# DLRM-style forward: embedding lookup, pairwise feature dots, three-layer top network

A Trainium2 kernel in raw Bass, and a series of changes to it. Each change is traced through the code, then its result is given.

For 512 samples the kernel builds 32 embeddings each: most tables are fetched by `pool` with indirect DMAs and transposed on `pe`, while the `PICK` smallest tables are looked up by multiplying table chunks with one-hot matrices. `act` splits each small table into a rounded `high` part and `dve` makes the remainder `low`; the two engines share the one-hots, which sit in a ring of `HOT` = 16 slots. `pe` accumulates the picks in the banks of `two_ps`, `act` copies them into `emb`, and groups of 64 samples then go through dot products whose results are rearranged through DRAM into `pairs`. Three matmul layers, the first two with ReLU, follow, reusing the same PSUM banks. Every crossing between engines is ordered by counted semaphores such as `picked_done`, `pick_emb_ready`, `emb_ready` and `h1_dve`.

## The inputs

The reference program's inputs, by name, type and shape:

~~~text
dense_ctx: float32 [512, 16]
ids: int32 [512, 32]
tbl_0: float32 [1000, 128]
tbl_1: float32 [1250, 128]
tbl_2: float32 [1250, 128]
tbl_3: float32 [125000, 128]
tbl_4: float32 [12500, 128]
tbl_5: float32 [1000, 128]
tbl_6: float32 [12500, 128]
tbl_7: float32 [12500, 128]
tbl_8: float32 [12500, 128]
tbl_9: float32 [12500, 128]
tbl_10: float32 [1250, 128]
tbl_11: float32 [1000, 128]
tbl_12: float32 [1000, 128]
tbl_13: float32 [1000, 128]
tbl_14: float32 [1250, 128]
tbl_15: float32 [12500, 128]
tbl_16: float32 [1250, 128]
tbl_17: float32 [1250, 128]
tbl_18: float32 [1250, 128]
tbl_19: float32 [12500, 128]
tbl_20: float32 [12500, 128]
tbl_21: float32 [1000, 128]
tbl_22: float32 [1000, 128]
tbl_23: float32 [1000, 128]
tbl_24: float32 [1250, 128]
tbl_25: float32 [1250, 128]
tbl_26: float32 [1000, 128]
tbl_27: float32 [1000, 128]
tbl_28: float32 [1000, 128]
tbl_29: float32 [1250, 128]
tbl_30: float32 [1250, 128]
tbl_31: float32 [1250, 128]
W_top1: float32 [512, 512]
b_top1: float32 [512]
W_top2: float32 [512, 256]
b_top2: float32 [256]
W_top3: float32 [256, 1]
~~~

## The kernel

This version passes the check below.

~~~python
import concourse.bass as bass
from concourse import mybir
from contextlib import ExitStack
P = 128
B, F, D = 512, 32, 128
ROWS = [1000, 1250, 1250, 125000, 12500, 1000, 12500, 12500, 12500, 12500, 1250, 1000, 1000, 1000,
        1250, 12500, 1250, 1250, 1250, 12500, 12500, 1000, 1000, 1000, 1250, 1250, 1000, 1000,
        1000, 1250, 1250, 1250]
PICK = 13
PICKED = sorted(range(F), key=lambda f: (ROWS[f], f))[:PICK]
GATHERED = [f for f in range(F) if f not in PICKED]
SLOTS = GATHERED + PICKED
GF = len(GATHERED)
KR = [-(-ROWS[f] // P) for f in PICKED]
KRMAX = max(KR)
CHUNK0 = [sum(KR[:t]) for t in range(PICK + 1)]
STEPS = sorted(set(KR))
PIECE = 2
PIECES0 = KR[0] // PIECE
LOW_CUT, HOT_CUT = [4, 4, 2], [3]
def cut(k, sizes):
    at = [0]
    while at[-1] < k:
        at.append(min(k, at[-1] + sizes[min(len(at), len(sizes)) - 1]))
    return list(zip(at[:-1], at[1:]))
LOWS = [cut(KR[0], [PIECE])] + [cut(k, LOW_CUT) for k in KR[1:]]
LOW0 = [sum(len(p) for p in LOWS[:t]) for t in range(PICK + 1)]
BY_ACT = [0, 2, 2, 2, 2, 2, 2, 2, 2, 2, 2, 3, 4]
TWOS = -(-PICK // 2)
ACT0 = [sum(BY_ACT[:t]) for t in range(PICK + 1)]
GRP, BLK = 64, 128
GROUPS, BLOCKS = B // GRP, B // BLK
TB, SUB = 4, 32
MORE = GF - 4 * TB
BANKS = 1 + BLK // SUB
NB = BLOCKS * BANKS
TILES = [TB if k % BANKS else MORE for k in range(NB)]
TILE0 = [sum(TILES[:k]) for k in range(NB + 1)]
TURNED = PICK - 1
TABLES_HELD, IDS_HELD, HOT, AWAY, ROWS_HELD = 3, 4, 16, 8, 4
CTX = 16
PAIR_K = 16
PC = F * PAIR_K // P
H1, H2 = 512, 256
N1, N2 = H1 // P, H2 // P
PARTS = [(0, 2), (2, 3), (3, 4)]
def build(nc, row_ids, pick_ids, tables, picked, context, w1, w2, small, y):
    f32, f32r, i32, i16 = mybir.dt.float32, mybir.dt.float32r, mybir.dt.int32, mybir.dt.int16
    ALU = mybir.AluOpType
    ACT = mybir.ActivationFunctionType
    ctx = ExitStack()
    with ctx:
        def sb(name, shape, dt):
            return ctx.enter_context(nc.sbuf_tensor(name, shape, dt))
        def pb(name):
            return ctx.enter_context(nc.psum_tensor(name, [P, B], f32))
        def sem(name):
            return ctx.enter_context(nc.semaphore(name))
        ident = sb("ident", [P, P], f32)
        id_sb = sb("id_sb", [P, 2, TILE0[NB]], i32)
        row_no = sb("row_no", [P, TILE0[NB]], i32)
        rows = sb("rows", [P, ROWS_HELD, TB, D], f32)
        emb = sb("emb", [P, B, F], f32)
        own_row_i = sb("own_row_i", [P, len(STEPS), KRMAX], i32)
        less_row = sb("less_row", [P, len(STEPS), KRMAX], f32)
        pick_id = sb("pick_id", [P, IDS_HELD, B], i16)
        home = sb("home", [P, 2, 2 * F, BLK // 4], f32)
        table = home[:, :, :, :].rearrange("p i c g -> p (i c g)")[:, 0:TABLES_HELD * KRMAX * D].rearrange(
            "p (t n) -> p t n", t=TABLES_HELD)
        high = sb("high", [P, TABLES_HELD, KRMAX * D], f32r)
        low = sb("low", [P, TABLES_HELD, KRMAX * D], f32r)
        onehot = sb("onehot", [P, HOT, B], f32r)
        away = sb("away", [P, AWAY, B], mybir.dt.float16)
        dot_sb = home
        pairs = sb("pairs", [P, BLOCKS, 4, PC, BLK // 4], f32)
        w1_sb = sb("w1_sb", [P, PC, H1], f32)
        w2_sb = sb("w2_sb", [P, N1, H2], f32)
        small_sb = sb("small_sb", [P, N1 + 2 * N2], f32)
        h1 = sb("h1", [P, N1, B], f32)
        h2 = sb("h2", [P, N2, B], f32)
        y_row = sb("y_row", [1, B], f32)
        b1 = small_sb[:, 0:N1]
        b2 = small_sb[:, N1:N1 + N2]
        w3 = small_sb[:, N1 + N2:N1 + 2 * N2]
        turn_ps = [pb(f"turn_ps{i}") for i in range(2)]
        free_ps = [pb(f"free_ps{i}") for i in range(2)]
        two_ps = [ctx.enter_context(nc.psum_tensor(f"two_ps{i}", [P, 2, B], f32)) for i in range(2)]
        pick_ps = [two_ps[(TWOS - 1) % 2][:, i, :] for i in range(2)]
        dot_ps = [free_ps, [two_ps[TWOS % 2][:, i, :] for i in range(2)]]
        own_ps = dot_ps[0][0][:, 0:len(STEPS) * KRMAX].rearrange("p (i k) -> p i k", k=KRMAX)
        h1_ps = [[pick_ps[r % 2][:, BLK * n:BLK * (n + 1)] for n in range(N1)] for r in range(BLOCKS - 1)]
        h1_ps += [[bank[:, 0:BLK] for bank in (turn_ps[0], turn_ps[1], dot_ps[0][1], dot_ps[1][0])]]
        h2_ps = [[dot_ps[0][0][:, 2 * BLK * n:2 * BLK * (n + 1)] for n in range(N2)],
                 [pick_ps[1][:, BLK * n:BLK * (n + 1)] for n in range(N2)],
                 [bank[:, 0:BLK] for bank in (dot_ps[1][1], dot_ps[0][0])]]
        y_ps = [pick_ps[0][0:1, 0:2 * BLK], pick_ps[0][0:1, 2 * BLK:3 * BLK], pick_ps[1][0:1, 0:BLK]]
        last_dot_ps = [dot_ps[1][1], dot_ps[0][1]]
        LAST = BLOCKS - 1
        dot_out = [nc.dram_tensor(f"dot_out{r}", (4, F * (F + 1), BLK // 4), f32).ap() for r in range(BLOCKS)]
        row_ids_in = sem("row_ids_in")
        pick_ids_in = [sem(f"pick_ids_in{t}") for t in range(PICK)]
        piece_in = [sem(f"piece_in{j}") for j in range(PIECES0)]
        table_in = [sem(f"table_in{t}") for t in range(PICK)]
        context_in = sem("context_in")
        weights_in = sem("weights_in")
        rows_in = [sem(f"rows_in{i}") for i in range(ROWS_HELD)]
        stored = sem("stored")
        ident_ready = sem("ident_ready")
        own_rows_made = sem("own_rows_made")
        own_row_ready = sem("own_row_ready")
        less_row_ready = sem("less_row_ready")
        row_no_ready = sem("row_no_ready")
        high_ready = sem("high_ready")
        low_ready = sem("low_ready")
        onehot_dve = sem("onehot_dve")
        away_ready = sem("away_ready")
        onehot_act = sem("onehot_act")
        picked_done = sem("picked_done")
        pick_emb_ready = sem("pick_emb_ready")
        turned = sem("turned")
        emb_ready = sem("emb_ready")
        last_emb_dve = sem("last_emb_dve")
        dots = sem("dots")
        dots_act = sem("dots_act")
        dots_dve = sem("dots_dve")
        dots_stored = [sem(f"dots_stored{r}") for r in range(BLOCKS)]
        pairs_in = [sem(f"pairs_in{r}") for r in range(BLOCKS)]
        h1_done = sem("h1_done")
        h1_act = sem("h1_act")
        h1_dve = sem("h1_dve")
        h2_done = sem("h2_done")
        h2_act = sem("h2_act")
        h2_dve = sem("h2_dve")
        y_done = sem("y_done")
        y_copied = sem("y_copied")
        def width(t):
            return KR[t] * D
        def by_dve(t):
            return CHUNK0[t] - ACT0[t]
        def samples(part):
            r0, r1 = PARTS[part]
            return slice(BLK * r0, BLK * r1)
        def copy_dots(copy, grp, j):
            at = GRP // 4 * (grp % 2) + GRP // 8 * j
            return copy(dot_sb[:, grp // 2 % 2, :, at:at + GRP // 8],
                        dot_ps[grp % 2][j][:, :].rearrange("p (g c) -> p c g", c=2 * F))
        def dots_store(queue, r, s):
            queue.dma_start(dot_out[r][s, 0:F * F, :].rearrange("(a j) g -> a j g", j=F),
                            dot_sb[32 * s:32 * s + 32, r % 2, F * (s % 2):F * (s % 2) + F, :]
                            ).then_inc(dots_stored[r], 16)
        def pairs_load(queue, r, q):
            skewed = dot_out[r].rearrange("s (a x) g -> a s x g", x=F + 1)
            queue.dma_start(pairs[32 * q:32 * q + 32, r, :, :, :].rearrange("a s c g -> a s (c g)"),
                            skewed[:, :, 1 + PC * q:1 + PC * (q + 1), :].rearrange("a s c g -> a s (c g)")
                            ).then_inc(pairs_in[r], 16)
        def copy_last_emb(copy, half):
            out = emb[:, B - SUB:B, 8 * half:8 * half + 8].rearrange("p b (i f) -> p i b f", i=TB // 2)
            return copy(out, turn_ps[(NB - 1 + half) % 2][:, 0:2 * P].rearrange("p (i b f) -> p i b f", i=TB // 2, f=4))
        def copy_last_dots(copy, half):
            at = BLK // 4 - GRP // 8 + GRP // 16 * half
            return copy(dot_sb[:, LAST % 2, :, at:at + GRP // 16],
                        last_dot_ps[half][:, 0:B // 2].rearrange("p (g c) -> p c g", c=2 * F))
        block = ctx.enter_context(nc.Block())
        @block.sync
        def _(sp):
            def ids_load(t):
                if t >= IDS_HELD:
                    sp.wait_ge(onehot_dve, by_dve(t - IDS_HELD + 1))
                    sp.wait_ge(away_ready, ACT0[t - IDS_HELD + 1])
                sp.dma_start(pick_id[:, t % IDS_HELD, :],
                             pick_ids[t:t + 1, :].broadcast_to([P, B])).then_inc(pick_ids_in[t], 16)
            def table_load(t):
                if t >= TABLES_HELD:
                    sp.wait_ge(low_ready, LOW0[t - TABLES_HELD + 1])
                sp.dma_start(table[:, t % TABLES_HELD, 0:width(t)],
                             picked[P * CHUNK0[t]:P * CHUNK0[t + 1], :].rearrange("(p k) d -> p (k d)", k=KR[t])
                             ).then_inc(table_in[t], 16)
            sp.dma_start(id_sb[:, :, :], row_ids).then_inc(row_ids_in, 16)
            ids_load(0)
            first = picked[0:P * KR[0], :].rearrange("(p k) d -> p (k d)", k=KR[0])
            n = PIECE * D
            for j in range(PIECES0):
                sp.dma_start(table[:, 0, n * j:n * (j + 1)], first[:, n * j:n * (j + 1)]).then_inc(piece_in[j], 16)
            for t in range(1, PICK):
                ids_load(t)
                table_load(t)
            for r in range(BLOCKS):
                sp.dma_start(dot_out[r][:, F * F:F * F + CTX, :], context[r]).then_inc(context_in, 16)
            sp.dma_start(small_sb[:, :], small).then_inc(weights_in, 16)
            for c in (0, 2):
                sp.dma_start(w1_sb[:, c:c + 2, :], w1[:, c:c + 2, :]).then_inc(weights_in, 16)
            sp.dma_start(w2_sb[:, :, :], w2.rearrange("(c p) n -> p c n", p=P)).then_inc(weights_in, 16)
            sp.wait_ge(context_in, 16 * BLOCKS)
            def block_out(r):
                sp.wait_ge(dots_act, 2 * r + 2 + (r == LAST))
                sp.wait_ge(dots_dve, 2 * r + 2)
                for s in mine(r):
                    dots_store(sp, r, s)
            def block_in(r):
                sp.wait_ge(dots_stored[r], 64)
                for q in mine(r):
                    pairs_load(sp, r, q)
            def mine(r):
                return range(4 if r == 2 else 2)
            block_out(0)
            block_in(0)
            block_out(1)
            block_in(1)
            block_out(2)
            block_in(2)
            block_out(LAST)
            block_in(LAST)
            sp.wait_ge(y_copied, 2)
            sp.dma_start(y.rearrange("b o -> o b"), y_row[:, :]).then_inc(stored, 16)
            sp.wait_ge(stored, 16)
        @block.gpsimd
        def _(pool):
            for i, k in enumerate(STEPS):
                pool.iota(own_row_i[:, i, 0:k], [[1, k]], base=0, channel_multiplier=k).then_inc(own_rows_made, 1)
            pool.memset(ident[:, :], 0.0).then_inc(ident_ready, 1)
            pool.wait_ge(ident_ready, 1)
            pool.affine_select(out=ident[:, :], in_=ident[:, :], compare_op=ALU.not_equal, fill=1.0,
                               base=0, pattern=[[-1, P]], channel_multiplier=1).then_inc(ident_ready, 1)
            pool.wait_ge(row_no_ready, 1)
            for k in range(NB):
                if k >= ROWS_HELD:
                    pool.wait_ge(turned, k - ROWS_HELD + 1)
                for i in range(TILES[k]):
                    c = TILE0[k] + i
                    pool.indirect_dma_start(
                        rows[:, k % ROWS_HELD, i, :], None, tables,
                        bass.IndirectOffsetOnAxis(ap=row_no[:, c:c + 1], axis=0)
                    ).then_inc(rows_in[k % ROWS_HELD], 16)
        @block.vector
        def _(dve):
            def split_low(t, a, b):
                at = t % TABLES_HELD
                dve.tensor_tensor(low[:, at, a:b], table[:, at, a:b], high[:, at, a:b],
                                  ALU.subtract).then_inc(low_ready, 1)
            def make_onehots(t, k0, k1):
                i, k = STEPS.index(KR[t]), k0
                while k < k1:
                    c = CHUNK0[t] + k
                    n = min(k1 - k, HOT - c % HOT)
                    if c + n > HOT:
                        dve.wait_ge(picked_done, c + n - HOT)
                    ids = pick_id[:, t % IDS_HELD, :].unsqueeze(1).broadcast_to([P, n, B])
                    own = own_ps[:, i, k:k + n].unsqueeze(2).broadcast_to([P, n, B])
                    dve.tensor_tensor(onehot[:, c % HOT:c % HOT + n, :], ids, own, ALU.is_equal).then_inc(onehot_dve, n)
                    k += n
            def relu(out, sums, bias, n):
                return dve.tensor_scalar(out, sums, bias[:, n:n + 1], 0.0, ALU.add, ALU.max)
            def dots_out(grp):
                dve.wait_ge(dots, 2 * grp + 2)
                if grp >= 4:
                    dve.wait_ge(dots_stored[grp // 2 - 2], 64)
                copy_dots(dve.tensor_copy, grp, 1).then_inc(dots_dve, 1)
            dve.wait_ge(own_rows_made, len(STEPS))
            for i, k in enumerate(STEPS):
                dve.tensor_copy(own_ps[:, i, 0:k], own_row_i[:, i, 0:k]).then_inc(own_row_ready, 1)
            dve.wait_ge(row_ids_in, 16)
            dve.tensor_tensor(row_no[:, :], id_sb[:, 0, :], id_sb[:, 1, :].bitcast(f32), ALU.add).then_inc(row_no_ready, 1)
            dve.wait_ge(own_row_ready, len(STEPS))
            for i, k in enumerate(STEPS):
                dve.tensor_scalar(less_row[:, i, 0:k], own_ps[:, i, 0:k], -1.0, None, ALU.mult).then_inc(less_row_ready, 1)
            dve.wait_ge(pick_ids_in[0], 16)
            for j in range(PIECES0):
                make_onehots(0, PIECE * j, min(PIECE * (j + 1), KR[0] - BY_ACT[0]))
                dve.wait_ge(high_ready, j + 1)
                split_low(0, PIECE * D * j, PIECE * D * (j + 1))
            for t in range(1, PICK):
                dve.wait_ge(high_ready, PIECES0 + t)
                if t >= TABLES_HELD:
                    dve.wait_ge(picked_done, CHUNK0[t - TABLES_HELD + 1])
                dve.wait_ge(pick_ids_in[t], 16)
                hots = cut(KR[t] - BY_ACT[t], HOT_CUT)
                for i in range(max(len(hots), len(LOWS[t]))):
                    if i < len(LOWS[t]):
                        split_low(t, D * LOWS[t][i][0], D * LOWS[t][i][1])
                    if i < len(hots):
                        make_onehots(t, BY_ACT[t] + hots[i][0], BY_ACT[t] + hots[i][1])
            def relu1(r):
                dve.wait_ge(h1_done, r + 1)
                for n in range(N1):
                    last = relu(h1[:, n, BLK * r:BLK * (r + 1)], h1_ps[r][n], b1, n)
                last.then_inc(h1_dve, 1)
            for grp in range(GROUPS - 2):
                dots_out(grp)
            relu1(0)
            relu1(1)
            dots_out(GROUPS - 2)
            dve.wait_ge(turned, NB)
            copy_last_emb(dve.tensor_copy, 1).then_inc(last_emb_dve, 1)
            dve.wait_ge(dots, 2 * GROUPS)
            copy_last_dots(dve.tensor_copy, 0).then_inc(dots_dve, 1)
            relu1(2)
            for part in (0, 1):
                dve.wait_ge(h2_done, part + 1)
                for n in range(N2):
                    last = relu(h2[:, n, samples(part)], h2_ps[part][n], b2, n)
                last.then_inc(h2_dve, 1)
            for n in (1, 3):
                dve.wait_ge(h1_done, BLOCKS + n)
                relu(h1[:, n, samples(2)], h1_ps[LAST][n], b1, n).then_inc(h1_dve, 1)
            dve.wait_ge(h2_done, 4)
            relu(h2[:, 1, samples(2)], h2_ps[2][1], b2, 1).then_inc(h2_dve, 1)
        @block.scalar
        def _(act):
            def copy(out, in_):
                return act.activation(out, in_, ACT.Copy)
            def relu(out, sums, bias, n):
                return act.activation(out, sums, ACT.Relu, bias=bias[:, n:n + 1])
            def split_high(t):
                act.wait_ge(table_in[t], 16)
                if t >= TABLES_HELD:
                    act.wait_ge(picked_done, CHUNK0[t - TABLES_HELD + 1])
                at = t % TABLES_HELD
                copy(high[:, at, 0:width(t)], table[:, at, 0:width(t)]).then_inc(high_ready, 1)
            def make_away(t):
                i = STEPS.index(KR[t])
                act.wait_ge(pick_ids_in[t], 16)
                for k in range(BY_ACT[t]):
                    m = ACT0[t] + k
                    if m >= AWAY:
                        act.wait_ge(onehot_act, m - AWAY + 1)
                    act.activation(away[:, m % AWAY, :], pick_id[:, t % IDS_HELD, :], ACT.Abs,
                                   bias=less_row[:, i, k:k + 1]).then_inc(away_ready, 1)
            def make_onehots(t):
                for m in range(ACT0[t], ACT0[t + 1]):
                    c = CHUNK0[t] - ACT0[t] + m
                    act.wait_ge(away_ready, m + 1)
                    if c >= HOT:
                        act.wait_ge(picked_done, c - HOT + 1)
                    act.activation(onehot[:, c % HOT, :], away[:, m % AWAY, :], ACT.Relu, bias=1.0, scale=-1.0
                                   ).then_inc(onehot_act, 1)
            def pick_out(two):
                t0, t1 = 2 * two, min(2 * two + 2, PICK)
                act.wait_ge(picked_done, CHUNK0[t1])
                copy(emb[:, :, GF + t0:GF + t1],
                     two_ps[two % 2][:, 0:t1 - t0, :].rearrange("p t b -> p b t")).then_inc(pick_emb_ready, 1)
            def emb_out(k):
                act.wait_ge(turned, k + 1)
                r, u = divmod(k, BANKS)
                if u == 0:
                    out = emb[:, BLK * r:BLK * (r + 1), 4 * TB:GF]
                    in_ = turn_ps[k % 2][:, 0:MORE * P].rearrange("p (f b) -> p b f", f=MORE)
                else:
                    b0 = BLK * r + SUB * (u - 1)
                    out = emb[:, b0:b0 + SUB, 0:4 * TB].rearrange("p b (i f) -> p i b f", i=TB)
                    in_ = turn_ps[k % 2][:, :].rearrange("p (i b f) -> p i b f", i=TB, f=4)
                copy(out, in_).then_inc(emb_ready, 1)
            def dots_out(grp):
                act.wait_ge(dots, 2 * grp + 1)
                if grp >= 4:
                    act.wait_ge(dots_stored[grp // 2 - 2], 64)
                copy_dots(copy, grp, 0).then_inc(dots_act, 1)
            for j in range(PIECES0):
                act.wait_ge(piece_in[j], 16)
                n = PIECE * D
                copy(high[:, 0, n * j:n * (j + 1)], table[:, 0, n * j:n * (j + 1)]).then_inc(high_ready, 1)
            act.wait_ge(less_row_ready, len(STEPS))
            make_away(1)
            split_high(1)
            make_away(2)
            split_high(2)
            for t in range(PICK):
                if t + 1 < PICK:
                    make_onehots(t + 1)
                if t % 2 or t == PICK - 1:
                    pick_out(t // 2)
                if t:
                    emb_out(t - 1)
                if t + 3 < PICK:
                    make_away(t + 3)
                    split_high(t + 3)
            def half_out(r):
                act.wait_ge(dots_act, 2 * r + 2)
                act.wait_ge(dots_dve, 2 * r + 2)
                for s in (2, 3):
                    dots_store(act, r, s)
            def half_in(r):
                act.wait_ge(dots_stored[r], 64)
                for q in (2, 3):
                    pairs_load(act, r, q)
            dots_out(0)
            dots_out(1)
            half_out(0)
            emb_out(TURNED)
            dots_out(2)
            dots_out(3)
            half_in(0)
            for k in range(TURNED + 1, NB - 5):
                emb_out(k)
            half_out(1)
            dots_out(4)
            dots_out(5)
            emb_out(NB - 5)
            emb_out(NB - 4)
            half_in(1)
            dots_out(6)
            emb_out(NB - 3)
            emb_out(NB - 2)
            dots_out(7)
            act.wait_ge(turned, NB)
            copy_last_emb(copy, 0).then_inc(emb_ready, 1)
            act.wait_ge(dots, 2 * GROUPS)
            copy_last_dots(copy, 1).then_inc(dots_act, 1)
            act.wait_ge(dots_dve, GROUPS)
            act.wait_ge(dots_act, GROUPS + 1)
            for s in (2, 3):
                dots_store(act, LAST, s)
            act.wait_ge(dots_stored[LAST], 64)
            for q in (2, 3):
                pairs_load(act, LAST, q)
            for n in (0, 2):
                act.wait_ge(h1_done, BLOCKS + n)
                relu(h1[:, n, samples(2)], h1_ps[LAST][n], b1, n).then_inc(h1_act, 1)
            act.wait_ge(y_done, 1)
            copy(y_row[:, 0:3 * BLK].rearrange("p (r g s) -> p r s g", r=3, s=4),
                 pick_ps[0][0:1, 0:3 * BLK].rearrange("p (r s g) -> p r s g", r=3, s=4)).then_inc(y_copied, 1)
            act.wait_ge(h2_done, 3)
            relu(h2[:, 0, samples(2)], h2_ps[2][0], b2, 0).then_inc(h2_act, 1)
            act.wait_ge(y_done, 2)
            copy(y_row[:, 3 * BLK:B].rearrange("p (g s) -> p s g", s=4),
                 y_ps[2].rearrange("p (s g) -> p s g", s=4)).then_inc(y_copied, 1)
        @block.tensor
        def _(pe):
            def pick(t):
                if t >= 4:
                    pe.wait_ge(pick_emb_ready, t // 2 - 1)
                at, out = t % TABLES_HELD, two_ps[t // 2 % 2][:, t % 2, :]
                for k in range(KR[t]):
                    c = CHUNK0[t] + k
                    for i, (first, _) in enumerate(LOWS[t]):
                        if k == first:
                            pe.wait_ge(low_ready, LOW0[t] + i + 1)
                    if k < BY_ACT[t]:
                        pe.wait_ge(onehot_act, ACT0[t] + k + 1)
                    else:
                        pe.wait_ge(onehot_dve, by_dve(t) + k - BY_ACT[t] + 1)
                    pe.matmul(out, high[:, at, D * k:D * (k + 1)], onehot[:, c % HOT, :],
                              start=(k == 0), stop=False)
                    pe.matmul(out, low[:, at, D * k:D * (k + 1)], onehot[:, c % HOT, :],
                              start=False, stop=(k == KR[t] - 1)).then_inc(picked_done, 1)
            def turn(k):
                pe.wait_ge(rows_in[k % ROWS_HELD], 16 * sum(TILES[k % ROWS_HELD:k + 1:ROWS_HELD]))
                if k >= 2:
                    pe.wait_ge(emb_ready, k - 1)
                if k == NB - 1:
                    pe.wait_ge(emb_ready, k)
                for i in range(TILES[k]):
                    bank, at = k % 2, i
                    if k == NB - 1:
                        bank, at = (k + i // 2) % 2, i % 2
                    last = pe.transpose(turn_ps[bank][:, at * P:(at + 1) * P], rows[:, k % ROWS_HELD, i, :], ident[:, :])
                last.then_inc(turned, 1)
            def dot(grp, j):
                r, half = divmod(2 * grp + j, BANKS - 1)
                pe.wait_ge(emb_ready, BANKS * r + half + 2)
                if grp >= 2:
                    if j == 0:
                        pe.wait_ge(dots_act, grp - 1)
                    else:
                        pe.wait_ge(dots_dve, grp - 1)
                final = grp == GROUPS - 1 and j == 1
                if final:
                    pe.wait_ge(last_emb_dve, 1)
                    pe.wait_ge(dots_dve, grp)
                for i in range(GRP // 4):
                    g, h = divmod(i, 2)
                    b = GRP * grp + GRP // 2 * j + 2 * i
                    e = emb[:, b:b + 2, :].rearrange("p b f -> p (b f)")
                    bank = dot_ps[grp % 2][j]
                    if final:
                        bank, g = last_dot_ps[g // 4], g % 4
                    out = bank[64 * h:64 * h + 64, 64 * g:64 * g + 64]
                    last = pe.matmul(out, e, e, start=True, stop=True, tile_position=(0, 64 * h))
                last.then_inc(dots, 1)
            def dot_group(grp):
                dot(grp, 0)
                dot(grp, 1)
            def sum1(r, n):
                for c in range(PC):
                    last = pe.matmul(h1_ps[r][n], w1_sb[:, c, n * P:(n + 1) * P], pairs[:, r:r + 1, :, c, :],
                                     start=(c == 0), stop=(c == PC - 1))
                return last
            def layer1(r):
                pe.wait_ge(pairs_in[r], 64)
                for n in range(N1):
                    last = sum1(r, n)
                last.then_inc(h1_done, 1)
            def sum2(part, n, c):
                return pe.matmul(h2_ps[part][n], w2_sb[:, c, n * P:(n + 1) * P], h1[:, c, samples(part)],
                                 start=(c == 0), stop=(c == N1 - 1))
            def sum3(part):
                for c in range(N2):
                    last = pe.matmul(y_ps[part], w3[:, c:c + 1], h2[:, c, samples(part)],
                                     start=(c == 0), stop=(c == N2 - 1))
                return last
            pe.wait_ge(ident_ready, 2)
            for t in range(PICK):
                pick(t)
                if t:
                    turn(t - 1)
            pe.wait_ge(pick_emb_ready, TWOS)
            dot_group(0)
            dot_group(1)
            turn(TURNED)
            dot_group(2)
            dot_group(3)
            for k in range(TURNED + 1, NB - 5):
                turn(k)
            dot_group(4)
            dot_group(5)
            turn(NB - 5)
            turn(NB - 4)
            dot(6, 0)
            pe.wait_ge(weights_in, 64)
            layer1(0)
            layer1(1)
            turn(NB - 3)
            turn(NB - 2)
            dot(6, 1)
            dot(7, 0)
            pe.wait_ge(pairs_in[2], 64)
            pe.wait_ge(h1_dve, 1)
            sum1(2, 0)
            turn(NB - 1)
            sum1(2, 1)
            dot(7, 1)
            sum1(2, 2)
            sum1(2, 3).then_inc(h1_done, 1)
            pe.wait_ge(h1_dve, 2)
            pe.wait_ge(dots_act, GROUPS - 1)
            for n in range(N2):
                for c in range(N1):
                    last = sum2(0, n, c)
            last.then_inc(h2_done, 1)
            pe.wait_ge(h1_dve, 3)
            for n in range(N2):
                for c in range(N1):
                    last = sum2(1, n, c)
            last.then_inc(h2_done, 1)
            pe.wait_ge(pairs_in[LAST], 64)
            pe.wait_ge(emb_ready, NB)
            pe.wait_ge(dots_dve, GROUPS)
            pe.wait_ge(dots_act, GROUPS + 1)
            for n in range(N1):
                sum1(LAST, n).then_inc(h1_done, 1)
            pe.wait_ge(h2_dve, 2)
            sum3(0)
            sum3(1).then_inc(y_done, 1)
            for c in range(N1):
                if c % 2:
                    pe.wait_ge(h1_dve, BLOCKS + c // 2)
                else:
                    pe.wait_ge(h1_act, 1 + c // 2)
                for n in range(N2):
                    last = sum2(2, n, c)
                    if c == N1 - 1:
                        last.then_inc(h2_done, 1)
            pe.wait_ge(h2_act, 1)
            pe.wait_ge(h2_dve, 3)
            sum3(2).then_inc(y_done, 1)
def layout(inputs):
    import numpy as np
    ids = np.asarray(inputs["ids"])
    tbl = [np.asarray(inputs[f"tbl_{f}"]) for f in range(F)]
    start = np.cumsum([0] + [ROWS[f] for f in GATHERED])[:GF].astype(np.float32)
    def by_gather(a):
        tiles = []
        for r in range(BLOCKS):
            of = a[BLK * r:BLK * (r + 1)]
            tiles += [of[:, f] for f in range(4 * TB, GF)]
            tiles += [of[SUB * u:SUB * (u + 1), 4 * i:4 * i + 4].reshape(P) for u in range(BLK // SUB) for i in range(TB)]
        return np.stack(tiles, axis=1)
    starts = by_gather(np.broadcast_to(start, (B, GF)))
    row_ids = np.stack([by_gather(ids[:, GATHERED]), starts.view(ids.dtype)], axis=1)
    order = np.arange(B).reshape(BLOCKS, BLK // 4, 4).transpose(0, 2, 1).reshape(B)
    context = np.asarray(inputs["dense_ctx"])[order].T.reshape(CTX, BLOCKS, 4, BLK // 4).transpose(1, 2, 0, 3)
    w_top1 = np.asarray(inputs["W_top1"])
    place = np.zeros((F, F), np.int64)
    iu, ju = np.triu_indices(F, k=1)
    place[iu, ju] = place[ju, iu] = np.arange(len(iu))
    w1 = np.zeros((F, PAIR_K, H1), w_top1.dtype)
    for a in range(F - 1):
        for k in range(PAIR_K):
            i, j = divmod((F + 1) * a + k + 1, F)
            w1[a, k] = w_top1[place[SLOTS[i], SLOTS[j]]]
    w1[F - 1] = w_top1[len(iu):]
    small = np.concatenate([np.asarray(inputs["b_top1"]).reshape(N1, P).T,
                            np.asarray(inputs["b_top2"]).reshape(N2, P).T,
                            np.asarray(inputs["W_top3"]).reshape(N2, P).T], axis=1)
    return {
        "row_ids": np.ascontiguousarray(row_ids),
        "pick_ids": np.ascontiguousarray(np.ascontiguousarray(ids[:, PICKED].T).view(np.int16)[:, ::2]),
        "tables": np.concatenate([tbl[f] for f in GATHERED]),
        "picked": np.concatenate([np.pad(tbl[f], ((0, P * k - ROWS[f]), (0, 0))) for f, k in zip(PICKED, KR)]),
        "context": np.ascontiguousarray(context),
        "w1": np.ascontiguousarray(w1.reshape(F, 4, PC, H1).transpose(1, 0, 2, 3).reshape(P, PC, H1)),
        "w2": np.asarray(inputs["W_top2"]),
        "small": np.ascontiguousarray(small),
    }
def kernel(**inputs):
    import concourse.bacc as bacc
    from concourse.bass_utils import run_bass_kernel_spmd
    nc = bacc.Bacc("TRN2", target_bir_lowering=False, num_devices=1)
    arrays = layout(inputs)
    aps = [nc.dram_tensor(n, a.shape, mybir.dt.from_np(a.dtype), kind="ExternalInput").ap()
           for n, a in arrays.items()]
    y = nc.dram_tensor("y", (B, 1), mybir.dt.float32, kind="ExternalOutput").ap()
    build(nc, *aps, y)
    return run_bass_kernel_spmd(nc, [arrays], core_ids=[0]).results[0]["y"]
~~~

## The check

Each version is built for the chip and then run in the instruction-level simulator with its race detector on. The run must end, and the outputs must be finite and agree with the reference within bounds. A version can fail by a data race (a PSUM bank conflict among them), a semaphore race, a deadlock, NaN or inf, wrong values, a read of memory that it has not written, or a refusal by the build. The simulator fills memory that was never written with NaN and refuses most reads of bytes that still belong to an earlier tile.

## Change 1, to the kernel above

This one passes the check and is taken as given; some later changes start from it.

~~~diff
--- before.py
+++ after.py
@@ -6,7 +6,7 @@
 ROWS = [1000, 1250, 1250, 125000, 12500, 1000, 12500, 12500, 12500, 12500, 1250, 1000, 1000, 1000,
         1250, 12500, 1250, 1250, 1250, 12500, 12500, 1000, 1000, 1000, 1250, 1250, 1000, 1000,
         1000, 1250, 1250, 1250]
-PICK = 13
+PICK = 14
 PICKED = sorted(range(F), key=lambda f: (ROWS[f], f))[:PICK]
 GATHERED = [f for f in range(F) if f not in PICKED]
 SLOTS = GATHERED + PICKED
@@ -25,9 +25,11 @@
     return list(zip(at[:-1], at[1:]))
 LOWS = [cut(KR[0], [PIECE])] + [cut(k, LOW_CUT) for k in KR[1:]]
 LOW0 = [sum(len(p) for p in LOWS[:t]) for t in range(PICK + 1)]
-BY_ACT = [0, 2, 2, 2, 2, 2, 2, 2, 2, 2, 2, 3, 4]
+BY_ACT = [2, 2, 2, 2, 2, 2, 2, 2, 2, 2, 2, 3, 3, 3]
 TWOS = -(-PICK // 2)
 ACT0 = [sum(BY_ACT[:t]) for t in range(PICK + 1)]
+ACT_K0 = [KR[0] - BY_ACT[0]] + [0] * (PICK - 1)
+DVE_K0 = [0] + BY_ACT[1:]
 GRP, BLK = 64, 128
 GROUPS, BLOCKS = B // GRP, B // BLK
 TB, SUB = 4, 32
@@ -167,8 +169,7 @@
                 if t >= IDS_HELD:
                     sp.wait_ge(onehot_dve, by_dve(t - IDS_HELD + 1))
                     sp.wait_ge(away_ready, ACT0[t - IDS_HELD + 1])
-                sp.dma_start(pick_id[:, t % IDS_HELD, :],
-                             pick_ids[t:t + 1, :].broadcast_to([P, B])).then_inc(pick_ids_in[t], 16)
+                sp.dma_start(pick_id[:, t % IDS_HELD, :], pick_ids[:, t, :]).then_inc(pick_ids_in[t], 16)
             def table_load(t):
                 if t >= TABLES_HELD:
                     sp.wait_ge(low_ready, LOW0[t - TABLES_HELD + 1])
@@ -176,12 +177,12 @@
                              picked[P * CHUNK0[t]:P * CHUNK0[t + 1], :].rearrange("(p k) d -> p (k d)", k=KR[t])
                              ).then_inc(table_in[t], 16)
             sp.dma_start(id_sb[:, :, :], row_ids).then_inc(row_ids_in, 16)
-            ids_load(0)
             first = picked[0:P * KR[0], :].rearrange("(p k) d -> p (k d)", k=KR[0])
             n = PIECE * D
             for j in range(PIECES0):
                 sp.dma_start(table[:, 0, n * j:n * (j + 1)], first[:, n * j:n * (j + 1)]).then_inc(piece_in[j], 16)
-            for t in range(1, PICK):
+            table_load(1)
+            for t in range(2, PICK):
                 ids_load(t)
                 table_load(t)
             for r in range(BLOCKS):
@@ -327,7 +328,7 @@
                                    bias=less_row[:, i, k:k + 1]).then_inc(away_ready, 1)
             def make_onehots(t):
                 for m in range(ACT0[t], ACT0[t + 1]):
-                    c = CHUNK0[t] - ACT0[t] + m
+                    c = CHUNK0[t] + ACT_K0[t] - ACT0[t] + m
                     act.wait_ge(away_ready, m + 1)
                     if c >= HOT:
                         act.wait_ge(picked_done, c - HOT + 1)
@@ -354,18 +355,23 @@
                 if grp >= 4:
                     act.wait_ge(dots_stored[grp // 2 - 2], 64)
                 copy_dots(copy, grp, 0).then_inc(dots_act, 1)
+            for t in range(2):
+                act.dma_start(pick_id[:, t, :], pick_ids[:, t, :]).then_inc(pick_ids_in[t], 16)
             for j in range(PIECES0):
                 act.wait_ge(piece_in[j], 16)
                 n = PIECE * D
                 copy(high[:, 0, n * j:n * (j + 1)], table[:, 0, n * j:n * (j + 1)]).then_inc(high_ready, 1)
             act.wait_ge(less_row_ready, len(STEPS))
+            make_away(0)
+            make_onehots(0)
             make_away(1)
             split_high(1)
+            make_onehots(1)
             make_away(2)
             split_high(2)
             for t in range(PICK):
-                if t + 1 < PICK:
-                    make_onehots(t + 1)
+                if t + 2 < PICK:
+                    make_onehots(t + 2)
                 if t % 2 or t == PICK - 1:
                     pick_out(t // 2)
                 if t:
@@ -434,10 +440,10 @@
                     for i, (first, _) in enumerate(LOWS[t]):
                         if k == first:
                             pe.wait_ge(low_ready, LOW0[t] + i + 1)
-                    if k < BY_ACT[t]:
-                        pe.wait_ge(onehot_act, ACT0[t] + k + 1)
+                    if 0 <= k - ACT_K0[t] < BY_ACT[t]:
+                        pe.wait_ge(onehot_act, ACT0[t] + k - ACT_K0[t] + 1)
                     else:
-                        pe.wait_ge(onehot_dve, by_dve(t) + k - BY_ACT[t] + 1)
+                        pe.wait_ge(onehot_dve, by_dve(t) + k - DVE_K0[t] + 1)
                     pe.matmul(out, high[:, at, D * k:D * (k + 1)], onehot[:, c % HOT, :],
                               start=(k == 0), stop=False)
                     pe.matmul(out, low[:, at, D * k:D * (k + 1)], onehot[:, c % HOT, :],
@@ -593,7 +599,8 @@
                             np.asarray(inputs["W_top3"]).reshape(N2, P).T], axis=1)
     return {
         "row_ids": np.ascontiguousarray(row_ids),
-        "pick_ids": np.ascontiguousarray(np.ascontiguousarray(ids[:, PICKED].T).view(np.int16)[:, ::2]),
+        "pick_ids": np.ascontiguousarray(np.broadcast_to(
+            np.ascontiguousarray(ids[:, PICKED].T).view(np.int16)[:, ::2], (P, PICK, B))),
         "tables": np.concatenate([tbl[f] for f in GATHERED]),
         "picked": np.concatenate([np.pad(tbl[f], ((0, P * k - ROWS[f]), (0, 0))) for f, k in zip(PICKED, KR)]),
         "context": np.ascontiguousarray(context),
~~~

## Change 2, on top of change 1

~~~diff
--- before.py
+++ after.py
@@ -39,6 +39,7 @@
 TILES = [TB if k % BANKS else MORE for k in range(NB)]
 TILE0 = [sum(TILES[:k]) for k in range(NB + 1)]
 TURNED = PICK - 1
+WARM = 8
 TABLES_HELD, IDS_HELD, HOT, AWAY, ROWS_HELD = 3, 4, 16, 8, 4
 CTX = 16
 PAIR_K = 16
@@ -120,6 +121,7 @@
         picked_done = sem("picked_done")
         pick_emb_ready = sem("pick_emb_ready")
         turned = sem("turned")
+        last_pick_dve = sem("last_pick_dve")
         emb_ready = sem("emb_ready")
         last_emb_dve = sem("last_emb_dve")
         dots = sem("dots")
@@ -279,12 +281,15 @@
                     if i < len(LOWS[t]):
                         split_low(t, D * LOWS[t][i][0], D * LOWS[t][i][1])
                     if i < len(hots):
-                        make_onehots(t, BY_ACT[t] + hots[i][0], BY_ACT[t] + hots[i][1])
+                        make_onehots(t, DVE_K0[t] + hots[i][0], DVE_K0[t] + hots[i][1])
             def relu1(r):
                 dve.wait_ge(h1_done, r + 1)
                 for n in range(N1):
                     last = relu(h1[:, n, BLK * r:BLK * (r + 1)], h1_ps[r][n], b1, n)
                 last.then_inc(h1_dve, 1)
+            dve.wait_ge(picked_done, CHUNK0[PICK])
+            dve.tensor_copy(emb[:, BLK:B, GF + PICK - 1], two_ps[(PICK - 1) // 2 % 2][:, (PICK - 1) % 2, BLK:B]
+                            ).then_inc(last_pick_dve, 1)
             for grp in range(GROUPS - 2):
                 dots_out(grp)
             relu1(0)
@@ -320,25 +325,31 @@
             def make_away(t):
                 i = STEPS.index(KR[t])
                 act.wait_ge(pick_ids_in[t], 16)
-                for k in range(BY_ACT[t]):
-                    m = ACT0[t] + k
+                for n in range(BY_ACT[t]):
+                    m, k = ACT0[t] + n, ACT_K0[t] + n
                     if m >= AWAY:
                         act.wait_ge(onehot_act, m - AWAY + 1)
                     act.activation(away[:, m % AWAY, :], pick_id[:, t % IDS_HELD, :], ACT.Abs,
                                    bias=less_row[:, i, k:k + 1]).then_inc(away_ready, 1)
             def make_onehots(t):
-                for m in range(ACT0[t], ACT0[t + 1]):
+                m = ACT0[t]
+                while m < ACT0[t + 1]:
                     c = CHUNK0[t] + ACT_K0[t] - ACT0[t] + m
-                    act.wait_ge(away_ready, m + 1)
-                    if c >= HOT:
-                        act.wait_ge(picked_done, c - HOT + 1)
-                    act.activation(onehot[:, c % HOT, :], away[:, m % AWAY, :], ACT.Relu, bias=1.0, scale=-1.0
-                                   ).then_inc(onehot_act, 1)
+                    n = min(ACT0[t + 1] - m, HOT - c % HOT, AWAY - m % AWAY)
+                    act.wait_ge(away_ready, m + n)
+                    if c + n > HOT:
+                        act.wait_ge(picked_done, c + n - HOT)
+                    act.activation(onehot[:, c % HOT:c % HOT + n, :], away[:, m % AWAY:m % AWAY + n, :], ACT.Relu,
+                                   bias=1.0, scale=-1.0).then_inc(onehot_act, n)
+                    m += n
             def pick_out(two):
                 t0, t1 = 2 * two, min(2 * two + 2, PICK)
                 act.wait_ge(picked_done, CHUNK0[t1])
                 copy(emb[:, :, GF + t0:GF + t1],
                      two_ps[two % 2][:, 0:t1 - t0, :].rearrange("p t b -> p b t")).then_inc(pick_emb_ready, 1)
+            def pick_one_out(t, b0, b1):
+                act.wait_ge(picked_done, CHUNK0[t + 1])
+                copy(emb[:, b0:b1, GF + t], two_ps[t // 2 % 2][:, t % 2, b0:b1]).then_inc(pick_emb_ready, 1)
             def emb_out(k):
                 act.wait_ge(turned, k + 1)
                 r, u = divmod(k, BANKS)
@@ -372,7 +383,9 @@
             for t in range(PICK):
                 if t + 2 < PICK:
                     make_onehots(t + 2)
-                if t % 2 or t == PICK - 1:
+                if t >= PICK - 2:
+                    pick_one_out(t, 0, B if t < PICK - 1 else BLK)
+                elif t % 2:
                     pick_out(t // 2)
                 if t:
                     emb_out(t - 1)
@@ -421,11 +434,11 @@
             for n in (0, 2):
                 act.wait_ge(h1_done, BLOCKS + n)
                 relu(h1[:, n, samples(2)], h1_ps[LAST][n], b1, n).then_inc(h1_act, 1)
+            act.wait_ge(h2_done, 3)
+            relu(h2[:, 0, samples(2)], h2_ps[2][0], b2, 0).then_inc(h2_act, 1)
             act.wait_ge(y_done, 1)
             copy(y_row[:, 0:3 * BLK].rearrange("p (r g s) -> p r s g", r=3, s=4),
                  pick_ps[0][0:1, 0:3 * BLK].rearrange("p (r s g) -> p r s g", r=3, s=4)).then_inc(y_copied, 1)
-            act.wait_ge(h2_done, 3)
-            relu(h2[:, 0, samples(2)], h2_ps[2][0], b2, 0).then_inc(h2_act, 1)
             act.wait_ge(y_done, 2)
             copy(y_row[:, 3 * BLK:B].rearrange("p (g s) -> p s g", s=4),
                  y_ps[2].rearrange("p (s g) -> p s g", s=4)).then_inc(y_copied, 1)
@@ -504,13 +517,16 @@
                                      start=(c == 0), stop=(c == N2 - 1))
                 return last
             pe.wait_ge(ident_ready, 2)
+            for _ in range(WARM):
+                pe.matmul(two_ps[1][:, 0, 0:P], ident[:, :], ident[:, :], start=True, stop=True)
             for t in range(PICK):
                 pick(t)
                 if t:
                     turn(t - 1)
-            pe.wait_ge(pick_emb_ready, TWOS)
+            pe.wait_ge(pick_emb_ready, TWOS + 1)
             dot_group(0)
             dot_group(1)
+            pe.wait_ge(last_pick_dve, 1)
             turn(TURNED)
             dot_group(2)
             dot_group(3)
@@ -547,15 +563,14 @@
                 for c in range(N1):
                     last = sum2(1, n, c)
             last.then_inc(h2_done, 1)
+            pe.wait_ge(h2_dve, 1)
+            sum3(0)
             pe.wait_ge(pairs_in[LAST], 64)
             pe.wait_ge(emb_ready, NB)
             pe.wait_ge(dots_dve, GROUPS)
             pe.wait_ge(dots_act, GROUPS + 1)
             for n in range(N1):
                 sum1(LAST, n).then_inc(h1_done, 1)
-            pe.wait_ge(h2_dve, 2)
-            sum3(0)
-            sum3(1).then_inc(y_done, 1)
             for c in range(N1):
                 if c % 2:
                     pe.wait_ge(h1_dve, BLOCKS + c // 2)
@@ -565,6 +580,8 @@
                     last = sum2(2, n, c)
                     if c == N1 - 1:
                         last.then_inc(h2_done, 1)
+            pe.wait_ge(h2_dve, 2)
+            sum3(1).then_inc(y_done, 1)
             pe.wait_ge(h2_act, 1)
             pe.wait_ge(h2_dve, 3)
             sum3(2).then_inc(y_done, 1)
~~~

The change adds warm-up matmuls, batches `act`'s one-hots, corrects the first table's `less_row` columns, splits the last pick's copy between `act` and `dve`, and reorders the `sum3` calls. Two things are to be checked: whether `act` and `dve` may both read the last pick's bank of `two_ps` after `picked_done`, and whether `pick_emb_ready` and `last_pick_dve` cover every `emb` sample before its `dot_group`.

With `PICK` = 14 the last pick is table 13, and `two_ps[(PICK - 1) // 2 % 2][:, (PICK - 1) % 2, BLK:B]` is the second half of `two_ps[0]`, columns 128 to 511. On `act`, `pick_one_out(t, 0, B if t < PICK - 1 else BLK)` reads columns 0 to 127 of that half. A half is 512 fp32 values, 2048 bytes, so both reads use one bank on all 128 partitions. `act` waits for `picked_done` at `CHUNK0[14]` = 118, and `dve.wait_ge(picked_done, CHUNK0[PICK])` waits for the same 118. One `pe` increment releases both. `act` never waits for `last_pick_dve`, and `dve` does not wait for `pick_emb_ready`.

The Trainium skill's page "PSUM — Partial Sum Buffer" forbids two engines on one bank and quadrant at once, reads against reads and disjoint columns included.

For the second place, `act` raises `pick_emb_ready` six times in `pick_out` and twice in `pick_one_out`: 8, which is `TWOS + 1`. `last_pick_dve` covers samples 128 to 511 before `dot_group(2)`. That place holds; the two unordered reads of one bank are a race.

Verdict: it fails with a data race.

Result: the version failed with a data race.

~~~text
PsumBankConflict: PSUM bank conflict (core 0): Activation READ(two_ps0) and the earlier DVE READ(two_ps0) both use PSUM bank 5, partitions 0-31, and nothing orders them: the earlier instruction is DVE instruction #73 and engine Activation is only synchronized with DVE instructions through #72. Two engines may not access one 2048-byte PSUM bank within the same 32-partition quadrant at the same time, reads included and whether or not their bytes overlap (here partitions 0-127 on DVE and 0-127 on Activation): the bank is one single-ported RAM per partition and the hardware does not arbitrate. On trn2 the NEFF runs to completion and NRT reports TRAINIUM_NC_ERROR_TYPE_PSUM_COLLISION (NRT_EXEC_COMPLETED_WITH_ERR, code 1004), a colliding read can return corrupted data and a colliding Activation or DVE write is mostly dropped; measured for every pairing of a PE write, an Activation read or write and a DVE read or write in one block, clean across quadrants and across banks. Order the two with a semaphore wait, or put them on different banks. (neuron-cc's scheduler fences such pairs, in a pass concourse does not run; Tile serializes the accesses to each PSUM bank.)
[cut]
~~~

## Change 3, on top of change 1

~~~diff
--- before.py
+++ after.py
@@ -279,7 +279,7 @@
                     if i < len(LOWS[t]):
                         split_low(t, D * LOWS[t][i][0], D * LOWS[t][i][1])
                     if i < len(hots):
-                        make_onehots(t, BY_ACT[t] + hots[i][0], BY_ACT[t] + hots[i][1])
+                        make_onehots(t, DVE_K0[t] + hots[i][0], DVE_K0[t] + hots[i][1])
             def relu1(r):
                 dve.wait_ge(h1_done, r + 1)
                 for n in range(N1):
@@ -320,15 +320,15 @@
             def make_away(t):
                 i = STEPS.index(KR[t])
                 act.wait_ge(pick_ids_in[t], 16)
-                for k in range(BY_ACT[t]):
-                    m = ACT0[t] + k
+                for n in range(BY_ACT[t]):
+                    m, k = ACT0[t] + n, ACT_K0[t] + n
                     if m >= AWAY:
                         act.wait_ge(onehot_act, m - AWAY + 1)
                     act.activation(away[:, m % AWAY, :], pick_id[:, t % IDS_HELD, :], ACT.Abs,
                                    bias=less_row[:, i, k:k + 1]).then_inc(away_ready, 1)
             def make_onehots(t):
                 for m in range(ACT0[t], ACT0[t + 1]):
-                    c = CHUNK0[t] + ACT_K0[t] - ACT0[t] + m
+                    c = CHUNK0[t] - ACT0[t] + m
                     act.wait_ge(away_ready, m + 1)
                     if c >= HOT:
                         act.wait_ge(picked_done, c - HOT + 1)
~~~

The change indexes `less_row` through `ACT_K0`, starts `dve`'s chunks at `DVE_K0`, and drops `ACT_K0` from the chunk number in `act`'s `make_onehots`. Two things are to be checked: whether the `less_row` columns used by `make_away(0)` match the chunks their one-hots stand for, and whether each `onehot` slot `pick(0)` reads is filled by the engine whose semaphore it awaits.

`ACT_K0[0]` is `KR[0] - BY_ACT[0]` = 8 - 2 = 6, so `m, k = ACT0[t] + n, ACT_K0[t] + n` puts distances from `less_row` columns 6 and 7 into `away` slots 0 and 1. These stand for chunks 6 and 7. `c = CHUNK0[t] - ACT0[t] + m` is 0 and 1, so `act` stores their one-hots in slots 0 and 1.

For table 0, `dve` fills slots 0 to 5; its call for j = 3 is empty. Table 1 fills 8 and 9 on `act` and 10 to 15 on `dve`. Slots 6 and 7 come up again for chunks 22 and 23, whose `dve` call waits for `picked_done` at 24 - 16 = 8.

In `pick(0)`, k = 6 waits for `onehot_act` at 1, which the write of slot 0 raises. The matmul then reads `onehot[:, c % HOT, :]` at slot 6 with `picked_done` at most 6, so nothing has written it. Slots 0 and 1 are also written by both engines with no order, a second fault, but those bytes are written; slot 6 holds no data when it is read.

Verdict: it reads memory that it has not written, or goes out of bounds.

Result: the version read memory that it had not written, or went out of bounds.

~~~text
RuntimeError: Attempt to read data for sbuf tensor onehot (id: 17) accessed memory that's uninitialized
~~~

## Change 4, on top of change 1

~~~diff
--- before.py
+++ after.py
@@ -25,7 +25,8 @@
     return list(zip(at[:-1], at[1:]))
 LOWS = [cut(KR[0], [PIECE])] + [cut(k, LOW_CUT) for k in KR[1:]]
 LOW0 = [sum(len(p) for p in LOWS[:t]) for t in range(PICK + 1)]
-BY_ACT = [2, 2, 2, 2, 2, 2, 2, 2, 2, 2, 2, 3, 3, 3]
+BY_ACT = [2, 1, 2, 2, 2, 2, 2, 2, 2, 2, 2, 3, 3, 3]
+ALONE = 2
 TWOS = -(-PICK // 2)
 ACT0 = [sum(BY_ACT[:t]) for t in range(PICK + 1)]
 ACT_K0 = [KR[0] - BY_ACT[0]] + [0] * (PICK - 1)
@@ -64,6 +65,7 @@
         rows = sb("rows", [P, ROWS_HELD, TB, D], f32)
         emb = sb("emb", [P, B, F], f32)
         own_row_i = sb("own_row_i", [P, len(STEPS), KRMAX], i32)
+        own_row = sb("own_row", [P, KR[0]], f32)
         less_row = sb("less_row", [P, len(STEPS), KRMAX], f32)
         pick_id = sb("pick_id", [P, IDS_HELD, B], i16)
         home = sb("home", [P, 2, 2 * F, BLK // 4], f32)
@@ -240,6 +242,10 @@
                                   ALU.subtract).then_inc(low_ready, 1)
             def make_onehots(t, k0, k1):
                 i, k = STEPS.index(KR[t]), k0
+                while t < ALONE and k < k1:
+                    dve.tensor_scalar(onehot[:, CHUNK0[t] + k, :], pick_id[:, t, :], own_row[:, k:k + 1], None,
+                                      ALU.is_equal).then_inc(onehot_dve, 1)
+                    k += 1
                 while k < k1:
                     c = CHUNK0[t] + k
                     n = min(k1 - k, HOT - c % HOT)
@@ -259,9 +265,10 @@
             dve.wait_ge(own_rows_made, len(STEPS))
             for i, k in enumerate(STEPS):
                 dve.tensor_copy(own_ps[:, i, 0:k], own_row_i[:, i, 0:k]).then_inc(own_row_ready, 1)
+            dve.tensor_copy(own_row[:, :], own_row_i[:, 0, 0:KR[0]]).then_inc(own_row_ready, 1)
             dve.wait_ge(row_ids_in, 16)
             dve.tensor_tensor(row_no[:, :], id_sb[:, 0, :], id_sb[:, 1, :].bitcast(f32), ALU.add).then_inc(row_no_ready, 1)
-            dve.wait_ge(own_row_ready, len(STEPS))
+            dve.wait_ge(own_row_ready, len(STEPS) + 1)
             for i, k in enumerate(STEPS):
                 dve.tensor_scalar(less_row[:, i, 0:k], own_ps[:, i, 0:k], -1.0, None, ALU.mult).then_inc(less_row_ready, 1)
             dve.wait_ge(pick_ids_in[0], 16)
@@ -270,16 +277,19 @@
                 dve.wait_ge(high_ready, j + 1)
                 split_low(0, PIECE * D * j, PIECE * D * (j + 1))
             for t in range(1, PICK):
+                dve.wait_ge(pick_ids_in[t], 16)
+                hots = cut(KR[t] - BY_ACT[t], HOT_CUT if t >= ALONE else [3, KR[t]])
+                if t < ALONE:
+                    make_onehots(t, DVE_K0[t] + hots[0][0], DVE_K0[t] + hots[0][1])
+                    hots = hots[1:]
                 dve.wait_ge(high_ready, PIECES0 + t)
                 if t >= TABLES_HELD:
                     dve.wait_ge(picked_done, CHUNK0[t - TABLES_HELD + 1])
-                dve.wait_ge(pick_ids_in[t], 16)
-                hots = cut(KR[t] - BY_ACT[t], HOT_CUT)
                 for i in range(max(len(hots), len(LOWS[t]))):
                     if i < len(LOWS[t]):
                         split_low(t, D * LOWS[t][i][0], D * LOWS[t][i][1])
                     if i < len(hots):
-                        make_onehots(t, BY_ACT[t] + hots[i][0], BY_ACT[t] + hots[i][1])
+                        make_onehots(t, DVE_K0[t] + hots[i][0], DVE_K0[t] + hots[i][1])
             def relu1(r):
                 dve.wait_ge(h1_done, r + 1)
                 for n in range(N1):
@@ -317,15 +327,16 @@
                     act.wait_ge(picked_done, CHUNK0[t - TABLES_HELD + 1])
                 at = t % TABLES_HELD
                 copy(high[:, at, 0:width(t)], table[:, at, 0:width(t)]).then_inc(high_ready, 1)
+            def away_from(t, n):
+                i, m, k = STEPS.index(KR[t]), ACT0[t] + n, ACT_K0[t] + n
+                if m >= AWAY:
+                    act.wait_ge(onehot_act, m - AWAY + 1)
+                act.activation(away[:, m % AWAY, :], pick_id[:, t % IDS_HELD, :], ACT.Abs,
+                               bias=less_row[:, i, k:k + 1]).then_inc(away_ready, 1)
             def make_away(t):
-                i = STEPS.index(KR[t])
                 act.wait_ge(pick_ids_in[t], 16)
-                for k in range(BY_ACT[t]):
-                    m = ACT0[t] + k
-                    if m >= AWAY:
-                        act.wait_ge(onehot_act, m - AWAY + 1)
-                    act.activation(away[:, m % AWAY, :], pick_id[:, t % IDS_HELD, :], ACT.Abs,
-                                   bias=less_row[:, i, k:k + 1]).then_inc(away_ready, 1)
+                for n in range(BY_ACT[t]):
+                    away_from(t, n)
             def make_onehots(t):
                 for m in range(ACT0[t], ACT0[t + 1]):
                     c = CHUNK0[t] + ACT_K0[t] - ACT0[t] + m
@@ -361,11 +372,14 @@
                 act.wait_ge(piece_in[j], 16)
                 n = PIECE * D
                 copy(high[:, 0, n * j:n * (j + 1)], table[:, 0, n * j:n * (j + 1)]).then_inc(high_ready, 1)
-            act.wait_ge(less_row_ready, len(STEPS))
-            make_away(0)
+                if j == 1:
+                    act.wait_ge(less_row_ready, len(STEPS))
+                    act.wait_ge(pick_ids_in[0], 16)
+                if 1 <= j <= BY_ACT[0]:
+                    away_from(0, j - 1)
             make_onehots(0)
+            split_high(1)
             make_away(1)
-            split_high(1)
             make_onehots(1)
             make_away(2)
             split_high(2)
~~~

The change makes `dve`'s one-hots for the first two tables one chunk at a time from a new `own_row`, and interleaves `away_from(0, ...)` with the first table's pieces on `act`. Two things are to be checked: whether `own_row` is complete under `own_row_ready` before `make_onehots` reads it, and whether `act` and `dve` together fill each `onehot` chunk of both tables exactly once with its own rows.

`own_row_ready` receives one increment for each of the two `STEPS` and one from `dve.tensor_copy(own_row[:, :], own_row_i[:, 0, 0:KR[0]])`: three. `dve.wait_ge(own_row_ready, len(STEPS) + 1)` asks for 3 and stands before the first `make_onehots`. The Trainium skill's page "VectorE: DVE Perf Modes" says a per-partition scalar can be read stale on the same engine without a semaphore; here the wait supplies it. Column k holds row 8p + k, which suits both tables, since each has 8 chunks.

For table 0, `dve` writes chunks 0 to 5. `away_from(0, j - 1)` at j = 1 and 2 uses `less_row` columns 6 and 7, after waits on `less_row_ready` and `pick_ids_in[0]`, and `make_onehots(0)` fills slots 6 and 7. For table 1, `BY_ACT[1]` = 1 gives `act` slot 8 with column 0. `cut(7, [3, 8])` yields 0–3 and 3–7, so from `DVE_K0[1]` = 1 `dve` covers columns 1 to 7 in slots 9 to 15.

These are the sixteen slots' first writes, one each. `pe` waits for `onehot_act` at 1, 2 and 3, and for `onehot_dve` at 1 to 6, then 7 to 13, matching the increments.

Verdict: it passes the check.

Result: the version passed the check.

## Change 5, on top of change 1

~~~diff
--- before.py
+++ after.py
@@ -6,7 +6,7 @@
 ROWS = [1000, 1250, 1250, 125000, 12500, 1000, 12500, 12500, 12500, 12500, 1250, 1000, 1000, 1000,
         1250, 12500, 1250, 1250, 1250, 12500, 12500, 1000, 1000, 1000, 1250, 1250, 1000, 1000,
         1000, 1250, 1250, 1250]
-PICK = 14
+PICK = 13
 PICKED = sorted(range(F), key=lambda f: (ROWS[f], f))[:PICK]
 GATHERED = [f for f in range(F) if f not in PICKED]
 SLOTS = GATHERED + PICKED
@@ -279,7 +279,7 @@
                     if i < len(LOWS[t]):
                         split_low(t, D * LOWS[t][i][0], D * LOWS[t][i][1])
                     if i < len(hots):
-                        make_onehots(t, BY_ACT[t] + hots[i][0], BY_ACT[t] + hots[i][1])
+                        make_onehots(t, DVE_K0[t] + hots[i][0], DVE_K0[t] + hots[i][1])
             def relu1(r):
                 dve.wait_ge(h1_done, r + 1)
                 for n in range(N1):
@@ -320,8 +320,8 @@
             def make_away(t):
                 i = STEPS.index(KR[t])
                 act.wait_ge(pick_ids_in[t], 16)
-                for k in range(BY_ACT[t]):
-                    m = ACT0[t] + k
+                for n in range(BY_ACT[t]):
+                    m, k = ACT0[t] + n, ACT_K0[t] + n
                     if m >= AWAY:
                         act.wait_ge(onehot_act, m - AWAY + 1)
                     act.activation(away[:, m % AWAY, :], pick_id[:, t % IDS_HELD, :], ACT.Abs,
~~~

The change returns `PICK` to 13, keeps the fourteen-entry `BY_ACT`, and takes `make_away`'s `less_row` columns from `ACT_K0` and `dve`'s chunk starts from `DVE_K0`. Two things are to be checked: whether the `less_row` columns in `make_away(0)` match the `onehot` chunks that `make_onehots(0)` fills, and whether `ACT0`, `by_dve` and `DVE_K0` stay consistent when `BY_ACT` is longer than `PICK`.

`ACT_K0[0]` is 8 - 2 = 6, and `make_away(0)` runs n = 0, 1 with `m, k = ACT0[t] + n, ACT_K0[t] + n`: `away` slots 0 and 1 take `less_row` columns 6 and 7. In `make_onehots(0)`, `c` is 0 + 6 - 0 + m, so these become `onehot` slots 6 and 7. `dve` fills 0 to 5, because its upper bound is `KR[0] - BY_ACT[0]` = 6. Columns and slots agree, and `pick(0)` waits for `onehot_act` at 1 and 2 for k = 6 and 7.

`ACT0` has 14 entries, each a sum of `BY_ACT[:t]` with t at most 13, so entry 13 of `BY_ACT` enters no sum. `ACT0[11]`, `ACT0[12]` and `ACT0[13]` are 22, 25 and 28, and `CHUNK0` is 88, 98 and 108 there, so `by_dve` is 66, 73 and 80. Table 11 shows the fit: `DVE_K0[11]` = 3, `dve` makes chunks 3 to 9, and `pe` waits for `onehot_dve` at 66 + k - 3 + 1, from 67 to 73. Table 12 likewise takes 74 to 80. Every table loop ends at `PICK`, so the spare `DVE_K0[13]` is never read.

Verdict: it passes the check.

Result: the version passed the check.

## Change 6, on top of change 5

~~~diff
--- before.py
+++ after.py
@@ -6,7 +6,7 @@
 ROWS = [1000, 1250, 1250, 125000, 12500, 1000, 12500, 12500, 12500, 12500, 1250, 1000, 1000, 1000,
         1250, 12500, 1250, 1250, 1250, 12500, 12500, 1000, 1000, 1000, 1250, 1250, 1000, 1000,
         1000, 1250, 1250, 1250]
-PICK = 13
+PICK = 14
 PICKED = sorted(range(F), key=lambda f: (ROWS[f], f))[:PICK]
 GATHERED = [f for f in range(F) if f not in PICKED]
 SLOTS = GATHERED + PICKED
@@ -39,6 +39,7 @@
 TILES = [TB if k % BANKS else MORE for k in range(NB)]
 TILE0 = [sum(TILES[:k]) for k in range(NB + 1)]
 TURNED = PICK - 1
+WARM = 8
 TABLES_HELD, IDS_HELD, HOT, AWAY, ROWS_HELD = 3, 4, 16, 8, 4
 CTX = 16
 PAIR_K = 16
@@ -327,18 +328,24 @@
                     act.activation(away[:, m % AWAY, :], pick_id[:, t % IDS_HELD, :], ACT.Abs,
                                    bias=less_row[:, i, k:k + 1]).then_inc(away_ready, 1)
             def make_onehots(t):
-                for m in range(ACT0[t], ACT0[t + 1]):
+                m = ACT0[t]
+                while m < ACT0[t + 1]:
                     c = CHUNK0[t] + ACT_K0[t] - ACT0[t] + m
-                    act.wait_ge(away_ready, m + 1)
-                    if c >= HOT:
-                        act.wait_ge(picked_done, c - HOT + 1)
-                    act.activation(onehot[:, c % HOT, :], away[:, m % AWAY, :], ACT.Relu, bias=1.0, scale=-1.0
-                                   ).then_inc(onehot_act, 1)
+                    n = min(ACT0[t + 1] - m, HOT - c % HOT, AWAY - m % AWAY)
+                    act.wait_ge(away_ready, m + n)
+                    if c + n > HOT:
+                        act.wait_ge(picked_done, c + n - HOT)
+                    act.activation(onehot[:, c % HOT:c % HOT + n, :], away[:, m % AWAY:m % AWAY + n, :], ACT.Relu,
+                                   bias=1.0, scale=-1.0).then_inc(onehot_act, n)
+                    m += n
             def pick_out(two):
                 t0, t1 = 2 * two, min(2 * two + 2, PICK)
                 act.wait_ge(picked_done, CHUNK0[t1])
                 copy(emb[:, :, GF + t0:GF + t1],
                      two_ps[two % 2][:, 0:t1 - t0, :].rearrange("p t b -> p b t")).then_inc(pick_emb_ready, 1)
+            def pick_one_out(t, b0, b1):
+                act.wait_ge(picked_done, CHUNK0[t + 1])
+                copy(emb[:, b0:b1, GF + t], two_ps[t // 2 % 2][:, t % 2, b0:b1]).then_inc(pick_emb_ready, 1)
             def emb_out(k):
                 act.wait_ge(turned, k + 1)
                 r, u = divmod(k, BANKS)
@@ -372,7 +379,12 @@
             for t in range(PICK):
                 if t + 2 < PICK:
                     make_onehots(t + 2)
-                if t % 2 or t == PICK - 1:
+                if t == PICK - 2:
+                    pick_one_out(t, 0, B)
+                elif t == PICK - 1:
+                    pick_one_out(t, 0, BLK)
+                    pick_one_out(t, BLK, B)
+                elif t % 2:
                     pick_out(t // 2)
                 if t:
                     emb_out(t - 1)
@@ -421,11 +433,11 @@
             for n in (0, 2):
                 act.wait_ge(h1_done, BLOCKS + n)
                 relu(h1[:, n, samples(2)], h1_ps[LAST][n], b1, n).then_inc(h1_act, 1)
+            act.wait_ge(h2_done, 3)
+            relu(h2[:, 0, samples(2)], h2_ps[2][0], b2, 0).then_inc(h2_act, 1)
             act.wait_ge(y_done, 1)
             copy(y_row[:, 0:3 * BLK].rearrange("p (r g s) -> p r s g", r=3, s=4),
                  pick_ps[0][0:1, 0:3 * BLK].rearrange("p (r s g) -> p r s g", r=3, s=4)).then_inc(y_copied, 1)
-            act.wait_ge(h2_done, 3)
-            relu(h2[:, 0, samples(2)], h2_ps[2][0], b2, 0).then_inc(h2_act, 1)
             act.wait_ge(y_done, 2)
             copy(y_row[:, 3 * BLK:B].rearrange("p (g s) -> p s g", s=4),
                  y_ps[2].rearrange("p (s g) -> p s g", s=4)).then_inc(y_copied, 1)
@@ -504,13 +516,16 @@
                                      start=(c == 0), stop=(c == N2 - 1))
                 return last
             pe.wait_ge(ident_ready, 2)
+            for _ in range(WARM):
+                pe.matmul(two_ps[1][:, 0, 0:P], ident[:, :], ident[:, :], start=True, stop=True)
             for t in range(PICK):
                 pick(t)
                 if t:
                     turn(t - 1)
-            pe.wait_ge(pick_emb_ready, TWOS)
+            pe.wait_ge(pick_emb_ready, TWOS + 1)
             dot_group(0)
             dot_group(1)
+            pe.wait_ge(pick_emb_ready, TWOS + 2)
             turn(TURNED)
             dot_group(2)
             dot_group(3)
@@ -547,15 +562,14 @@
                 for c in range(N1):
                     last = sum2(1, n, c)
             last.then_inc(h2_done, 1)
+            pe.wait_ge(h2_dve, 1)
+            sum3(0)
             pe.wait_ge(pairs_in[LAST], 64)
             pe.wait_ge(emb_ready, NB)
             pe.wait_ge(dots_dve, GROUPS)
             pe.wait_ge(dots_act, GROUPS + 1)
             for n in range(N1):
                 sum1(LAST, n).then_inc(h1_done, 1)
-            pe.wait_ge(h2_dve, 2)
-            sum3(0)
-            sum3(1).then_inc(y_done, 1)
             for c in range(N1):
                 if c % 2:
                     pe.wait_ge(h1_dve, BLOCKS + c // 2)
@@ -565,6 +579,8 @@
                     last = sum2(2, n, c)
                     if c == N1 - 1:
                         last.then_inc(h2_done, 1)
+            pe.wait_ge(h2_dve, 2)
+            sum3(1).then_inc(y_done, 1)
             pe.wait_ge(h2_act, 1)
             pe.wait_ge(h2_dve, 3)
             sum3(2).then_inc(y_done, 1)
~~~

The change sets `PICK` to 14, adds warm-up matmuls, batches `act`'s one-hots, copies the last two picks in three pieces on `act`, and reorders the `sum3` calls. Two things are to be checked: whether the waits for `TWOS + 1` and `TWOS + 2` on `pick_emb_ready` precede every read of the samples they cover, and whether the earlier `sum3(0)` writes `y_ps` only after `pick_ps[0]` is free.

`act` raises `pick_emb_ready` once per `pick_out` at t = 1, 3, 5, 7, 9, 11, then once for table 12 whole, once for table 13 samples 0 to 127 and once for samples 128 to 511: 6, 7, 8, 9 in its FIFO order. `TWOS + 1` is 8 and stands before `dot_group(0)` and `dot_group(1)`, which end at sample 127. `TWOS + 2` is 9 and stands before `turn(TURNED)` and `dot_group(2)`, whose reads begin at sample 128.

`pick_ps[0]` is `two_ps[0][:, 0, :]`. After table 12 is copied, it holds `h1_ps[0]` and `h1_ps[2]`, which `dve` reads in `relu1(0)` and `relu1(2)`. `pe.wait_ge(h1_dve, 3)` precedes the part 1 `sum2` calls, and the moved `sum3(0)` comes after them, so both readers are done. `pe.wait_ge(h2_dve, 1)` makes its `h2` input ready.

The `sum1(LAST, n)` calls that follow use four other banks. `sum3(1)` writes separate columns of `pick_ps[0]` and raises `y_done`. The Trainium skill's page "TensorE: Matmul & The Clock Gate" has matmuls complete in program order, so `act` copies both finished sums, while `sum3(2)` writes `pick_ps[1]`.

Verdict: it passes the check.

Result: the version passed the check.
